# Half-precision node tables for the one-hot selection matrices of the window pass, with edge keys scaled on the scalar engine

A Trainium2 kernel in raw Bass, reviewed for correctness before it was run.

## The reference

~~~python
import numpy as np
import jax
import jax.numpy as jnp
def _softmax(x, axis=-1):
    return jax.nn.softmax(x, axis=axis)
def _gelu(x):
    return jax.nn.gelu(x, approximate=True)
def _silu(x):
    return jax.nn.silu(x)
def _sigmoid(x):
    return jax.nn.sigmoid(x)
def _layernorm(x, axis=-1, eps=1e-05):
    m = jnp.mean(x, axis=axis, keepdims=True)
    v = jnp.var(x, axis=axis, keepdims=True)
    return (x - m) / jnp.sqrt(v + eps)
def _scatter_add(tgt, idx, src, axis=0):
    return tgt.at[idx].add(src)
def _segment_sum(src, seg, n):
    return jax.ops.segment_sum(src, seg, n)
kernel_name = 'mk_gnn_preln_d2_gnn_r64_64d637'
def setup_inputs(seed: int=0):
    np.random.seed(seed)
    _w = jnp.asarray
    def _rec_inputs():
        import jax
        import jax.numpy as jnp
        _gk = jax.random.key(seed)
        x = -0.0005121 + 1.001 * jax.random.normal(jax.random.fold_in(_gk, 1), (100000, 64), jnp.float32)
        src = jax.random.randint(jax.random.fold_in(_gk, 2), (50000,), 0, 100000, jnp.int32)
        dst = jax.random.randint(jax.random.fold_in(_gk, 3), (50000,), 0, 100000, jnp.int32)
        _o = jnp.argsort(dst, stable=True)
        src = src[_o]
        dst = dst[_o]
        edge_attr_32 = -5.16925e-05 + 1.00005 * jax.random.normal(jax.random.fold_in(_gk, 13), (50000, 32), jnp.float32)
        edge_weight = jax.random.uniform(jax.random.fold_in(_gk, 15), (50000,), jnp.float32, 0.0, 0.999999)
        return (x, src, dst, edge_attr_32, edge_weight)
    x, src, dst, edge_attr_32, edge_weight = _rec_inputs()
    def _L0_gnn_setup():
        import jax, jax.numpy as jnp
        import numpy as np
        N_NODES = 50000
        N_EDGES = 12500
        D_IN = 64
        D_OUT = 64
        key = jax.random.key(seed)
        k_feat, k_src, k_dst, k_ew, k_wn, k_bn, k_ws = jax.random.split(key, 7)
        feat = jax.random.normal(k_feat, (N_NODES, D_IN), dtype=jnp.float32)
        src = jax.random.randint(k_src, (N_EDGES,), 0, N_NODES, dtype=jnp.int64)
        dst = jax.random.randint(k_dst, (N_EDGES,), 0, N_NODES, dtype=jnp.int64)
        edge_weight = jax.random.uniform(k_ew, (N_EDGES,), dtype=jnp.float32)
        W_neigh = jax.random.normal(k_wn, (D_IN, D_OUT), dtype=jnp.float32) / np.sqrt(D_IN)
        b_neigh = jax.random.normal(k_bn, (D_OUT,), dtype=jnp.float32) * 0.01
        W_self = jax.random.normal(k_ws, (D_OUT, D_IN), dtype=jnp.float32) / np.sqrt(D_IN)
        return {'feat': feat, 'src': src, 'dst': dst, 'edge_weight': edge_weight, 'W_neigh': W_neigh, 'b_neigh': b_neigh, 'W_self': W_self}
    _L0_gnn_all = _L0_gnn_setup()
    _L0_gnn_in = {k: v for k, v in _L0_gnn_all.items() if k in ('W_neigh', 'b_neigh', 'W_self')}
    del _L0_gnn_all
    def _L1_gnn_setup():
        import jax, jax.numpy as jnp
        import numpy as np
        N_NODES = 100000
        N_EDGES = 50000
        EDGE_OUT = 32
        HID = 128
        NODE_OUT = 64
        N_GRAPHS = 16
        key = jax.random.key(seed)
        ks = jax.random.split(key, 9)
        x = jax.random.normal(ks[0], (N_NODES, 64), dtype=jnp.float32)
        edge_index = jax.random.randint(ks[1], (2, N_EDGES), 0, N_NODES, dtype=jnp.int64)
        edge_attr = jax.random.normal(ks[2], (N_EDGES, EDGE_OUT), dtype=jnp.float32)
        u = jax.random.normal(ks[3], (N_GRAPHS, 1), dtype=jnp.float32)
        batch = jnp.sort(jax.random.randint(ks[4], (N_NODES,), 0, N_GRAPHS, dtype=jnp.int64))
        d_in = 3 * EDGE_OUT + 1
        W1 = jax.random.normal(ks[5], (d_in, HID), dtype=jnp.float32) / np.sqrt(d_in)
        b1 = jnp.zeros((HID,), dtype=jnp.float32)
        W2 = jax.random.normal(ks[6], (HID, NODE_OUT), dtype=jnp.float32) / np.sqrt(HID)
        b2 = jnp.zeros((NODE_OUT,), dtype=jnp.float32)
        return {'x': x, 'edge_index': edge_index, 'edge_attr': edge_attr, 'u': u, 'batch': batch, 'W1': W1, 'b1': b1, 'W2': W2, 'b2': b2}
    _L1_gnn_all = _L1_gnn_setup()
    _L1_gnn_in = {k: v for k, v in _L1_gnn_all.items() if k in ('u', 'W1', 'b1', 'W2', 'b2')}
    del _L1_gnn_all
    return {'x': x, 'src': src, 'dst': dst, 'edge_attr_32': edge_attr_32, 'edge_weight': edge_weight, 'L0_gnn_W_neigh': _L0_gnn_in['W_neigh'], 'L0_gnn_b_neigh': _L0_gnn_in['b_neigh'], 'L0_gnn_W_self': _L0_gnn_in['W_self'], 'L1_gnn_u': _L1_gnn_in['u'], 'L1_gnn_W1': _L1_gnn_in['W1'], 'L1_gnn_b1': _L1_gnn_in['b1'], 'L1_gnn_W2': _L1_gnn_in['W2'], 'L1_gnn_b2': _L1_gnn_in['b2']}
def reference(x, src, dst, edge_attr_32, edge_weight, L0_gnn_W_neigh, L0_gnn_b_neigh, L0_gnn_W_self, L1_gnn_u, L1_gnn_W1, L1_gnn_b1, L1_gnn_W2, L1_gnn_b2):
    import jax
    import jax.numpy as jnp
    def _L0_gnn_ref(feat, src, dst, edge_weight, W_neigh, b_neigh, W_self):
        import jax, jax.numpy as jnp
        import numpy as np
        N_NODES = 50000
        N_EDGES = 12500
        D_IN = 64
        D_OUT = 64
        msg = feat[src] * edge_weight[:, None]
        agg = jax.ops.segment_sum(msg, dst, num_segments=feat.shape[0])
        neigh_feat = agg @ W_neigh + b_neigh
        self_feat = feat @ W_self.T
        return neigh_feat + self_feat
    def _L1_gnn_ref(x, edge_index, edge_attr, u, batch, W1, b1, W2, b2):
        import jax, jax.numpy as jnp
        import numpy as np
        N_NODES = 100000
        N_EDGES = 50000
        EDGE_OUT = 32
        HID = 128
        NODE_OUT = 64
        N_GRAPHS = 16
        N = x.shape[0]
        row = edge_index[0]
        seg_sum = jax.ops.segment_sum(edge_attr, row, num_segments=N)
        seg_max = jax.ops.segment_max(edge_attr, row, num_segments=N)
        cnt = jax.ops.segment_sum(jnp.ones((edge_attr.shape[0], 1), edge_attr.dtype), row, num_segments=N)
        seg_mean = seg_sum / jnp.maximum(cnt, 1.0)
        seg_max = jnp.where(cnt > 0, seg_max, 0.0)
        h = jnp.concatenate([seg_sum, seg_max, seg_mean, u[batch]], axis=1)
        h = jax.nn.relu(h @ W1 + b1)
        return h @ W2 + b2
    edge_index = jnp.stack([src, dst])
    batch0 = jnp.zeros((100000,), jnp.int32)
    h = jnp.maximum(_layernorm(x, axis=-1), 0.0)
    x = x + _L0_gnn_ref(h, src, dst, edge_weight, L0_gnn_W_neigh, L0_gnn_b_neigh, L0_gnn_W_self)
    h = jnp.maximum(_layernorm(x, axis=-1), 0.0)
    x = x + _L1_gnn_ref(h, edge_index, edge_attr_32, L1_gnn_u, batch0, L1_gnn_W1, L1_gnn_b1, L1_gnn_W2, L1_gnn_b2)
    return x
_drawn_inputs = setup_inputs
def setup_inputs(seed=0):
    import zlib
    import numpy as np
    out = dict(_drawn_inputs(seed))
    spreads = {'L1_gnn_b1': (0.0, 0.1), 'L1_gnn_b2': (0.0, 0.1)}
    factors = {'L0_gnn_b_neigh': 6.786}
    for name, (base, spread) in spreads.items():
        noise = np.random.default_rng([zlib.crc32(name.encode()), seed]).standard_normal(out[name].shape)
        drawn = base * np.exp(spread * noise) if base else spread * noise
        out[name] = jnp.asarray(drawn.astype(out[name].dtype))
    for name, factor in factors.items():
        out[name] = (out[name] * factor).astype(out[name].dtype)
    return out
~~~

## The kernel before

This version passed the check below.

Parts that the change does not touch are left out, as marked.

~~~python
import math
from collections import deque
from contextlib import ExitStack
import concourse.bass as bass
from concourse import mybir
F32 = mybir.dt.float32
BF16 = mybir.dt.bfloat16
F16 = mybir.dt.float16
I32 = mybir.dt.int32
U32 = mybir.dt.uint32
ALU = mybir.AluOpType
ACT = mybir.ActivationFunctionType
AX = mybir.AxisListType.X
P = 128
GT = 8
DIGIT = 32
FLT_MAX = 3.4028234663852886e38
EPS = 1e-5
class Own:
    def __init__(self, sem, paced):
        self.sem, self.paced, self.done, self.n, self.at, self.per = sem, paced, 0, 0, None, 0
    def fold(self):
        self.done += self.n
        self.at, self.n = None, 0
    def loop(self, i, per):
        self.fold()
        self.at, self.per = i, per
    def end(self, trips):
        assert self.n == self.per, (self.n, self.per)
# ... lines 30 to 48 left out
def graph_layers(nc, x, src, dst, attr, weight, w_neigh, b_neigh, w_self, u, w1, b1, w2, b2, out):
    N, D = x.shape
    E, DE = attr.shape
    HID = w1.shape[1]
    KU = 3 * DE
    FT = E // P
    TAIL = E - FT * P
    NW = -(-N // P)
    LASTN = N - (NW - 1) * P
    NG = 2 * (-(-(FT + 1) // (2 * GT)))
    NT = NG * GT
    FG = FT // GT
    RT = FT - FG * GT
    MG = FG + 1
    RE = DE + 1
    PARTS = 3
    KEY = PARTS * D // 2
    RM = KEY + 1
    LANES = DIGIT * DIGIT
    WG = -(-NW // GT)
    NWP = WG * GT
    WF = (N // P) // GT
    WR = N // P - WF * GT
    MEAN = -(-E * P // N)
    CH = min(P, -(-(MEAN + 4 * math.isqrt(MEAN)) // 32) * 32)
    SL = CH
    HALF = GT // 2
    SB = max(n for n in range(GT, P + 1, GT) if NWP % n == 0)
    NB = NWP // SB
# ... lines 78 to 80 left out
    with ctx:
        def sb(name, shape, dt=F32):
            return ctx.enter_context(nc.sbuf_tensor(name, shape, dt))
        def sem(name):
            return ctx.enter_context(nc.semaphore(name))
        def dram(name, shape, dt=F32):
            return nc.dram_tensor(name, shape, dt, kind="Internal").ap()
        ROWS = E + P + 48
# ... lines 89 to 135 left out
        CODES = ("win", "dst")
# ... lines 137 to 172 left out
        RX = 8
# ... lines 174 to 192 left out
        ZC = 12
        ZW = SL * NWP * RE // (P * ZC)
# ... lines 195 to 198 left out
        XA = SB * RE // (GT * D)
        XR = XA + ZW // (GT * D)
        xs = [arena[:, SB * RE + b * GT * D:SB * RE + (b + 1) * GT * D].rearrange("p (k c) -> p k c", k=GT) for b in range(XA)]
        xs += [zeros[:, b * GT * D:(b + 1) * GT * D].rearrange("p (k c) -> p k c", k=GT) for b in range(XR - XA)]
        left = [sb(f"left{b}", [SB, SL]) for b in range(2)]
        order = sb("order", [SB, SL])
        order_i = sb("order_i", [SB, SL], I32)
        place_i = sb("place_i", [SB, SL], I32)
        slots = [sb(f"slots{b}", [SB, SL], BF16) for b in range(2)]
        key_s = sb("key_s", [SB, SL])
        flags = [sb(f"flags{b}", [SB, 3, SL]) for b in range(2)]
        run_n = sb("run_n", [SB, SL])
        last_k = sb("last_k", [SB, SL])
        win_n = sb("win_n", [SB, NB], I32)
        win_ok = sb("win_ok", [SB, NB])
        end_n = sb("end_n", [SL, NWP])
        ps_all = ctx.enter_context(nc.psum_tensor("ps", [P, 8 * 512], F32))
        ps = [ps_all[:, 512 * n:512 * n + 512] for n in range(8)]
        paced = {e: sem(f"paced_{e}") for e in ("sp", "pool", "act", "dve", "pe")}
        owns = {e: Own(sem(f"own_{e}"), paced[e] if e in ("pool", "act") else None) for e in ("pool", "act", "dve", "pe")}
        def own_waits(eng, name):
            owns[name].eng = eng
            return owns[name]
        def over_steps(eng, n, step):
            step(0, 0, 1)
            with eng.Fori(0, n // 2 - 1) as i:
                for b in (1, 0):
                    step(i * 2 + (2 - b), b, i + (2 - b))
            step(n - 1, 1, n // 2)
        TRIPS = NG // 2
# ... lines 229 to 250 left out
        def place_dve(dve, own, r, hg, numbers, weights, sums_of, centre, keep, scale_of, spread_of):
# ... lines 252 to 277 left out
            def begins(g, was_scanned):
# ... lines 279 to 282 left out
                nc.vector.tensor_tensor(begin4[b][:, :, :].rearrange("p m (q l) -> p (m q) l", l=DIGIT),
                                        begin_all[b][:, :, 0:GT].rearrange("p l k -> p k l"),
                                        lane_of[:, :, :].rearrange("p m q -> p (m q)").unsqueeze(2).to_broadcast([P, GT, DIGIT]),
                                        ALU.mult).then_inc(r["begin"], 1)
            def looked(g):
                dve.wait_ge(r["look"], g + 1)
# ... lines 289 to 304 left out
            def indexed(g, was_guarded):
                at = slice(g * GT, g * GT + GT)
                dve.wait_ge(own.sem, was_guarded)
                nc.vector.scalar_tensor_tensor(idx_win[:, at], pos_g[:, :], 0.0, trash[:, at], ALU.max, ALU.min).then_inc(r["idx"], 1)
            def place(g):
                placed(based(looked(g)))
# ... lines 311 to 530 left out
        def wide(a):
            return a.unsqueeze(2).to_broadcast([P, GT, D])
        def split(own, part, value, left):
            own(nc.vector.tensor_copy(part[:, :, 0, :], value))
            own(nc.vector.tensor_tensor(left, value, part[:, :, 0, :], ALU.subtract))
# ... lines 536 to 539 left out
        LAG = 4
        NODES_AHEAD = 7
# ... lines 542 to 574 left out
        EARLY = RX
        FIRST_BESIDE = EARLY
# ... lines 577 to 579 left out
        SORT_AT = [EARLY + 1 + 5 * n for n in range(NB)]
        SORT_END = [at + 5 for at in SORT_AT]
# ... lines 582 to 597 left out
        RING = 4
# ... lines 599 to 601 left out
        XW, CW, AW, FW = GT * D, GT * RM, GT * RE, 2 * 3 * SL
        KC = CH + 1
# ... lines 604 to 609 left out
        SW = GT * SL // 2
        s_in = [flat[0:SL, RING * (XW + CW + AW + FW) + b * SW:RING * (XW + CW + AW + FW) + (b + 1) * SW].bitcast(BF16)
                for b in range(RING)]
        taken = [RING * (XW + CW + AW + FW + SW)]
        def part_of(tile, parts, *shape):
            size = math.prod(shape)
            at = taken[0]
            taken[0] += size
            piece = tile[0:parts, at:at + size]
            if len(shape) == 1:
                return piece
            return piece.rearrange("p (k c) -> p k c", k=shape[0])
        pick = [part_of(flat, P, GT * P // 2).bitcast(BF16).rearrange("p (k c) -> p k c", k=GT) for _ in range(2)]
        c0_row = part_of(flat, P, GT * D // 2).bitcast(BF16).rearrange("p (k c) -> p k c", k=GT)
        c0_one = part_of(flat, P, SL // 2).bitcast(BF16)
        c0_sum = part_of(flat, P, D)
        bias_left = part_of(flat, P, D)
        node_n = part_of(flat, P, GT, P)
        bias_part = part_of(flat, P, KEY).bitcast(BF16).rearrange("p (n c) -> p n c", n=PARTS)
        assert taken[0] <= NT * RE
        taken[0] = 0
        perm = part_of(arena, SL, GT * SL)
        sums, tops, means = (part_of(arena, P, 2 * SL) for _ in range(3))
        hid = part_of(arena, P, GT * SL)
        v_left = part_of(arena, SL, GT, D)
        v_part = [parts_of(part_of(arena, SL, GT, KEY)) for _ in range(2)]
        sel = [part_of(arena, SL, GT * P // 2).bitcast(BF16).rearrange("p (k c) -> p k c", k=GT) for _ in range(2)]
        assert taken[0] <= 2 * SB * RE
        o_bank, pp_bank, z_bank, v_bank = (0, 1), 3, (4, 5, 6, 7), 2
        z_all = ps_all[:, 4 * 512:8 * 512].rearrange("p (q c) -> p q c", c=512)
        zq_ps = z_all[:, :, 0:2 * SL]
        w = {n: sem(f"win_{n}") for n in ("perm", "pp", "u", "z", "hid", "v_ps", "high",
                                          "left", "mid", "v", "sel", "pick", "picked", "o_ps", "y")}
        summed_out = [sem(f"win_summed_out{b}") for b in range(RING)]
        ch_loaded = [sem(f"win_ch_loaded{b}") for b in range(RING)]
        a_loaded = [sem(f"win_a_loaded{b}") for b in range(RING)]
        def nth(g):
            return g // RING + 1
        BY_SYNC = GT - 2
        def load_group(pool, g):
            b = g % RING
            pool.dma_start(a_in[b][0:SL, :, :], win_rows[:, g * GT:g * GT + GT, :]).then_inc(a_loaded[b], 16)
            pool.dma_start(s_in[b][:, :], slot_d[g * GT:g * GT + GT, :].rearrange("w s -> (w s)").unsqueeze(0)
                           .to_broadcast([SL, GT * SL])).then_inc(a_loaded[b], 16)
            for q in range(4):
                two = flag_d[g * HALF + q].rearrange("f h s -> (f h s)")
                pool.dma_start(f_in[b][DE * q:DE * q + DE, :, :].rearrange("p f s -> p (f s)"),
                               two.unsqueeze(0).to_broadcast([DE, 3 * 2 * SL])).then_inc(a_loaded[b], 16)
        with nc.Block() as block:
            @block.sync
            def _(sp):
# ... lines 661 to 673 left out
                sp.dma_start(b1c[:, :], b1.rearrange("(p o) -> p o", o=1)).then_inc(loaded["weights"], 16)
                sp.dma_start(u0[:, :], u[0:1, :].to_broadcast([P, 1])).then_inc(loaded["weights"], 16)
                sp.dma_start(w2_sb[:, :], w2).then_inc(loaded["weights"], 16)
                sp.dma_start(b2b[:, :], b2.unsqueeze(0).to_broadcast([P, D])).then_inc(loaded["weights"], 16)
                sp.dma_start(bnb[:, :], b_neigh.unsqueeze(0).to_broadcast([P, D])).then_inc(loaded["weights"], 16)
                attr_pt = attr[0:FT * P, :].rearrange("(p t) c -> p t c", p=P)
                step_t = 4 * GT
# ... lines 681 to 703 left out
                def store(n):
                    kind, g = steps[n]
                    sp.wait_ge(ln["kept"], n + 1)
                    if kind == "node":
                        if g == WG - 1:
# ... lines 709 to 720 left out
                def take(n):
                    if n >= 1:
                        sp.wait_ge(srt["k_ps"], n)
                    sp.dma_start(kb[:, :, :], win_rows[:, n * SB:n * SB + SB, :]).then_inc(key_in, 16)
                def sorted_rows(n):
                    sp.wait_ge(srt["sorted"], n + 1)
                    sp.dma_start(slot_d[n * SB:n * SB + SB, :], slots[n % 2][:, :]).then_inc(order_out[n % 2], 16)
                    for f in range(3):
                        sp.dma_start(pairs_of(n, f),
# ... lines 730 to 738 left out
                for n in range(NB):
                    sp.dma_start(win_n[:, n:n + 1],
                                 starts_d[1, n * SB:n * SB + SB].rearrange("(p o) -> p o", o=1)).then_inc(loaded["counts"], 16)
                sp.wait_ge(made["starts"], 1)
                sp.dma_start(starts_d[0, :].rearrange("(p l) -> p l", p=DIGIT), start_i["dst"][:, :]).then_inc(starts_out, 16)
                sp.wait_ge(starts_out, 16)
                sp.dma_start(starts[:, :, :], starts_d.unsqueeze(0)).then_inc(loaded["starts"], 16)
                for n in range(first_tail, len(steps) + LAG):
                    if n >= LAG:
# ... lines 748 to 757 left out
                for b in range(XR):
                    sp.wait_ge(xs_out[b], 16 * (len(range(b, WG, XR)) + (b == (WG - 1) % XR)))
                for b in range(2):
                    sp.wait_ge(msg_out[b], 16 * (len(range(b, MG, 2)) + (b == FG % 2)))
# ... lines 762 to 767 left out
            def _(pool):
# ... lines 769 to 822 left out
                    gather(g)
                pool.wait_ge(zeroed, 16 * ZC)
                pool.wait_ge(loaded["attr"], 16 * (-(-FT // (4 * GT)) + 1))
                pool.wait_ge(made["rows"], 1)
                for t in range(FT + 1):
                    if t % GT == 0:
                        pool.wait_ge(r_win["idx"], t // GT + 1)
                    scatter(t)
                pool.wait_ge(made["srcs"], 1)
                for g in range(EARLY, MG):
                    gather(g)
                pool.wait_ge(win_sent, 16 * (FT + 1))
                own(nc.gpsimd.iota(node_n[:, :, :], [[P, GT], [1, P]], base=0, channel_multiplier=0,
                                   allow_small_or_imprecise_dtypes=True))
                pool.wait_ge(order_out[0], 64)
                for g in range(RING):
                    load_group(pool, g)
                pool.wait_ge(made["starts"], 4)
                with pool.If(pool.value_load(unsorted_i[0:1, 0:1], min_val=0, max_val=1) > 0):
                    pool.wait_ge(r_dst["idx"], NG)
                    pool.wait_ge(made["messages"], 1)
                    def resend(g, n_in, count, parts):
                        pool.wait_ge(again_in, n_in)
                        nc.gpsimd.tensor_copy(idx_st[:, :], idx_msg[:, g * GT:g * GT + GT]).then_inc(again_own, 1)
                        pool.wait_ge(again_own, g + 1)
                        for k, part in enumerate(parts):
# ... lines 849 to 861 left out
            def _(dve):
# ... lines 863 to 899 left out
                def sums_of(n):
# ... lines 901 to 907 left out
                    else:
                        dve.wait_ge(x_here[g % RX], g // RX * 16 * GT + 16 * min(GT, FT + 1 - g * GT))
                        rows_x = xg[g % RX]
                    summed[n] = own.note(nc.vector.tensor_reduce(stat[b][:, 0, :], rows_x[:, :, :], AX, ALU.add))
                def centre(n):
# ... lines 913 to 920 left out
                    nc.vector.scalar_tensor_tensor(xc[b][:, :, :], wide(stat[b][:, 0, :]), -1.0 / D, rows_x[:, :, :],
                                                   ALU.mult, ALU.add).then_inc(ln["centred"], 1)
                def spread_of(n):
                    if n is None:
# ... lines 925 to 927 left out
                def scale_of(n, back):
# ... lines 929 to 934 left out
                    if kind == "node":
                        nc.vector.reciprocal(stat[b][:, 2, :], stat[b][:, 3, :]).then_inc(ln["scale"], 1)
                    else:
                        inverse[n] = own.note(nc.vector.reciprocal(stat[b][:, 2, :], stat[b][:, 3, :]))
# ... lines 939 to 984 left out
                def keep_low(n):
# ... lines 986 to 988 left out
                    dve.wait_ge(own.sem, middle[n])
                    nc.vector.tensor_tensor(part[:, :, 2, :], rest[:, :, :], part[:, :, 1, :], ALU.subtract).then_inc(ln["kept"], 1)
                def numbers(g):
                    return [step_of[st] for st in beside_rank[g]] or [None, None]
# ... lines 993 to 1005 left out
                dve.sem_inc(hg["rows"], 1)
                dve.wait_ge(hg["base"], 1)
                own(nc.vector.tensor_scalar(unsorted_f[:, :], ps[6][0:DIGIT, 1:2], 1.0, None, ALU.min))
                own(nc.vector.tensor_copy(row_base[:, :], ps[6][0:DIGIT, 0:1]))
# ... lines 1010 to 1017 left out
                def sort_batch(n):
                    b = n % 2
                    f = flags[b]
                    dve.wait_ge(srt["k_ps"], n + 1)
                    done = own.note(nc.vector.scalar_tensor_tensor(left[0][:, :], k_ps[b], float(P), iota_n[0:SB, 0:SL],
                                                                   ALU.mult, ALU.add))
# ... lines 1024 to 1059 left out
                    own.note(nc.vector.tensor_scalar(f[:, 1, :], f[:, 1, :], FLT_MAX, None, ALU.mult))
                    run = own.note(nc.vector.tensor_tensor_scan(run_n[:, :], f[:, 0, :], ones[0:SB, 0:SL], 0.0, ALU.mult, ALU.add))
                    yield
                    ended = own.note(nc.vector.tensor_copy(last_k[:, SL - 1:SL], key_s[:, SL - 1:SL]))
                    dve.wait_ge(own.sem, run)
                    nc.vector.reciprocal(f[:, 2, :], run_n[:, :]).then_inc(srt["sorted"], 1)
                    yield
                    dve.wait_ge(own.sem, ended)
                    nc.vector.tensor_scalar(last_k[:, :], last_k[:, :], win_ok[:, n:n + 1], -1.0, ALU.mult,
                                            ALU.add).then_inc(srt["end"], 1)
                def ends(n):
                    dve.wait_ge(srt["e_ps"], n + 1)
                    nc.vector.tensor_copy(end_n[:, n * SB:n * SB + SB], z_ps).then_inc(srt["kept"], 1)
                dve.wait_ge(loaded["counts"], 16 * NB)
                own(nc.vector.tensor_scalar(win_ok[:, :], win_n[:, :], float(SL), None, ALU.is_le))
                def c0_rows():
                    own(nc.vector.tensor_copy(bias_part[:, 0, :], c0b[:, :]))
                    own(nc.vector.tensor_tensor(bias_left[:, :], c0b[:, :], bias_part[:, 0, :], ALU.subtract))
                    own(nc.vector.tensor_copy(bias_part[:, 1, :], bias_left[:, :]))
                    own(nc.vector.tensor_tensor(bias_part[:, 2, :], bias_left[:, :], bias_part[:, 1, :], ALU.subtract))
                    own(nc.vector.tensor_scalar(c0_sum[:, :], bias_part[:, 0, :], ident[:, 0:1], -1.0, ALU.mult, ALU.mult))
                    for n in range(1, PARTS):
                        own(nc.vector.tensor_scalar(bias_left[:, :], bias_part[:, n, :], ident[:, n:n + 1], -1.0, ALU.mult, ALU.mult))
                        own(nc.vector.tensor_tensor(c0_sum[:, :], c0_sum[:, :], bias_left[:, :], ALU.add))
                    own(nc.vector.tensor_copy(c0_row[0:PARTS, :, :], c0_sum[0:PARTS, :].unsqueeze(1).to_broadcast([PARTS, GT, D])))
                    own(nc.vector.memset(c0_one[0:PARTS, :], 1.0))
                def bias_row():
                    own(nc.vector.tensor_copy(bias_part[:, 0, :], biasb[:, :]))
                    own(nc.vector.tensor_tensor(bias_left[:, :], biasb[:, :], bias_part[:, 0, :], ALU.subtract))
                    own(nc.vector.tensor_copy(bias_part[:, 1, :], bias_left[:, :]))
                    own(nc.vector.tensor_tensor(bias_part[:, 2, :], bias_left[:, :], bias_part[:, 1, :], ALU.subtract))
                    for c in range(2):
                        own(nc.vector.memset(pick[c][CH:KC, :, :], 1.0))
                    for b in range(RING):
                        own(nc.vector.tensor_copy(chunk_p[b][CH:KC, :, :, :],
                                                  bias_part[CH:KC, :, :].unsqueeze(1).to_broadcast([1, GT, PARTS, D])))
                def longest_count():
                    dve.wait_ge(loaded["starts"], 16)
                    own(nc.vector.tensor_tensor(counts[:, 0, :], starts[:, 0, 1:NW + 1], starts[:, 0, 0:NW], ALU.subtract))
# ... lines 1099 to 1105 left out
                LAST = len(steps) - 1
                sort = iter(())
                for kind, g in tail_steps:
# ... lines 1109 to 1128 left out
                    next(sort, None)
                    spread_of(n)
                    next(sort, None)
                    keep_low(n - LAG)
                    next(sort, None)
                    if kind == "edge" and g == SORT_END[-1] + 2:
                        ends(NB - 1)
                    if kind == "edge" and g == SORT_AT[0] + 1:
                        dve.wait_ge(win_sent, 16 * (FT + 1))
                        c0_rows()
                    if kind == "edge" and g == SORT_AT[0] + 2:
                        bias_row()
                    if kind == "edge" and g == SORT_AT[0] + 3:
                        longest_count()
                scale_of(LAST, 1)
                weigh(LAST - 1)
                kept_of(LAST - LAG)
                relu_of(LAST - 1)
                kept_of(LAST - 3)
                kept_of(LAST - 2)
                sums_of(LAST)
                centre(LAST)
                spread_of(LAST)
                scale_of(LAST + 1, 1)
                weigh(LAST)
# ... lines 1154 to 1164 left out
            def _(pe):
# ... lines 1166 to 1175 left out
                def project(n):
# ... lines 1177 to 1179 left out
                    if kind == "node" and g >= 1:
                        pe.wait_ge(ln["kept"], step_of["node", g - 1] + 1)
                    if kind == "edge" and g >= 2:
                        pe.wait_ge(ln["kept"], step_of["edge", g - 2] + 1)
                    for k in range(4):
                        last = nc.tensor.matmul(bank[:, P * k:P * k + P], hT[n % 2][:, k, :], weights[:, :],
# ... lines 1186 to 1192 left out
                def beside(g, first):
                    if g == 4 and first:
                        pe.wait_ge(loaded["weights"], 16 * 15)
                        pe.wait_ge(made["hbias"], 1)
                        nc.tensor.matmul(ps[2][:, 0:D], ws_raw[:, :, :].rearrange("p a c -> p (a c)"), ident[0:D, 0:D],
                                         start=True, stop=True).then_inc(made["wsT_ps"], 1)
                        nc.tensor.matmul(ps[3][:, 0:D], hrelu_b[:, :], w2_sb[:, :], start=True, stop=True).then_inc(made["c0_ps"], 1)
                    if g == FIRST_BESIDE and first:
                        pe.wait_ge(made["c0"], 1)
# ... lines 1202 to 1206 left out
                nc.tensor.matmul(ps[6][0:DIGIT, 1:2], ones[:, 0:DIGIT], falls[:, :],
                                 start=True, stop=True).then_inc(hg["base"], 1)
                def keys_of(n):
                    pe.wait_ge(key_in, 16 * (n + 1))
                    if n >= 2:
                        pe.wait_ge(srt["taken"], n - 1)
                    nc.tensor.matmul(k_ps[n % 2], kb[:, :, DE], ident[0:SL, 0:SL], start=True, stop=True).then_inc(srt["k_ps"], 1)
                pe.wait_ge(made["starts"], 1)
                for kind, g in tail_steps:
                    step(step_of[kind, g])
                    if kind == "edge" and g in SORT_END:
                        n = SORT_END.index(g)
                        pe.wait_ge(srt["end"], n + 1)
                        if n >= 1:
                            pe.wait_ge(srt["kept"], n)
                        nc.tensor.matmul(z_ps, last_k[:, :], ident[0:SB, 0:SB], start=True, stop=True).then_inc(srt["e_ps"], 1)
                    if kind == "edge" and g == SORT_AT[0] - 1:
                        keys_of(0)
                    if kind == "edge" and g - 3 in SORT_AT[:-1]:
                        keys_of(SORT_AT.index(g - 3) + 1)
                LAST = len(steps) - 1
# ... lines 1228 to 1231 left out
                project(LAST)
                pe.wait_ge(srt["kept"], NB)
                pe.wait_ge(made["starts"], 4)
                pe.wait_ge(ln["kept"], len(steps))
                with pe.If(pe.value_load(unsorted_i[0:1, 0:1], min_val=0, max_val=1) > 0):
                    rank_pe(pe, r_dst)
# ... lines 1238 to 1240 left out
            def _(act):
# ... lines 1242 to 1258 left out
                def relu(n):
# ... lines 1260 to 1262 left out
                    b = n % 2
                    act.wait_ge(ln["scale"], g + 1)
                    act.wait_ge(ln["h"], n)
                    if n >= 2:
# ... lines 1267 to 1270 left out
                def turned(n):
# ... lines 1272 to 1275 left out
                    nc.scalar.activation(hT[n % 2][:, :, :], hT_of[n % 2][:, :].rearrange("p (k c) -> p k c", c=P),
                                         ACT.Copy).then_inc(ln["hT"], 1)
                def step(n):
                    square(n)
# ... lines 1280 to 1290 left out
                LAST = len(steps) - 1
# ... lines 1292 to 1306 left out
        with nc.Block() as block:
            @block.sync
            def _(sp):
                at = [sp.alloc_register(f"at{k}") for k in range(BY_SYNC)]
                for g in range(WG):
                    b = g % RING
                    sp.reg_load(at, starts[0:1, 0, g * GT:g * GT + BY_SYNC])
                    if g >= RING:
                        sp.wait_ge(w["picked"], g - RING + 1)
                    for k in range(BY_SYNC):
                        sp.dma_start(chunk[b][0:CH, k, :], message[bass.ds(sp.snap(at[k]), CH), :]).then_inc(ch_loaded[b], 16)
            @block.gpsimd
            def _(pool):
# ... lines 1320 to 1328 left out
                STORE_LAG = 6
# ... lines 1330 to 1338 left out
                for b in range(RING):
                    pool.wait_ge(summed_out[b], 16 * (len(range(b, WG, RING)) + (b == (WG - 1) % RING)))
            @block.vector
            def _(dve):
                own = own_waits(dve, "dve")
                def permute(g):
                    dve.wait_ge(a_loaded[g % RING], nth(g) * (16 * 6))
                    if g >= 1:
                        dve.wait_ge(w["pp"], g)
                    nc.vector.tensor_scalar(perm[:, :], s_in[g % RING][:, :], row_n[0:SL, 0:1], None,
                                            ALU.is_equal).then_inc(w["perm"], 1)
                def scans(g):
                    f = f_in[g % RING]
                    data = ps[pp_bank][:, 0:2 * SL]
                    dve.wait_ge(w["pp"], g + 1)
                    if g >= 1:
                        dve.wait_ge(w["z"], g)
                    summed = own.note(nc.vector.tensor_tensor_scan(sums[:, :], f[:, 0, :], data, 0.0, ALU.mult, ALU.add))
                    topped = own.note(nc.vector.tensor_tensor_scan(tops[:, :], f[:, 1, :], data, 0.0, ALU.min, ALU.max))
                    dve.wait_ge(own.sem, summed)
                    nc.vector.tensor_tensor(means[:, :], sums[:, :], f[:, 2, :], ALU.mult).then_inc(w["u"], 1)
                    dve.wait_ge(own.sem, topped)
                def select(g):
                    if g >= 2:
                        dve.wait_ge(w["o_ps"], g - 1)
                    nc.vector.tensor_tensor(sel[g % 2][:, :, :], iota_n[0:SL, :].unsqueeze(1).to_broadcast([SL, GT, P]),
                                            end_n[:, g * GT:g * GT + GT].unsqueeze(2).to_broadcast([SL, GT, P]),
                                            ALU.is_equal).then_inc(w["sel"], 1)
                def picks(g):
                    b, c = g % RING, g % 2
                    n = min(GT, NW + GT - g * GT)
                    dve.wait_ge(ch_loaded[b], nth(g) * (16 * GT))
                    if g >= 2:
                        dve.wait_ge(w["picked"], g - 1)
                    nc.vector.scalar_tensor_tensor(pick[c][0:CH, :, :], chunk[b][0:CH, :, KEY].unsqueeze(2).to_broadcast([CH, GT, P]),
                                                   float(g * GT * P), node_n[0:CH, :, :],
                                                   ALU.subtract, ALU.is_equal).then_inc(w["pick"], 1)
                def value_left(g):
                    dve.wait_ge(w["high"], g + 1)
                    if g >= 1:
                        dve.wait_ge(w["v"], g)
                    nc.vector.tensor_tensor(v_left[:, :, :], ps[v_bank][0:SL, :].rearrange("p (k c) -> p k c", c=D),
                                            v_part[g % 2][:, :, 0, :],
                                            ALU.subtract).then_inc(w["left"], 1)
                def value_low(g):
                    dve.wait_ge(w["mid"], g + 1)
                    nc.vector.tensor_tensor(v_part[g % 2][:, :, 2, :], v_left[:, :, :], v_part[g % 2][:, :, 1, :],
                                            ALU.subtract).then_inc(w["v"], 1)
                permute(0)
                scans(0)
# ... lines 1389 to 1402 left out
            def _(pe):
# ... lines 1404 to 1427 left out
                def outer(g):
                    pe.wait_ge(w["hid"], g + 1)
                    if g >= 1:
                        pe.wait_ge(w["left"], g)
                    nc.tensor.matmul(ps[v_bank][0:SL, :], c0_one[0:PARTS, :], c0_row[0:PARTS, :, :].rearrange("p k c -> p (k c)"),
                                     start=True, stop=False)
# ... lines 1434 to 1437 left out
                def neighbours(g):
                    b, c = g % RING, g % 2
                    pe.wait_ge(w["pick"], g + 1)
                    if g >= 2:
                        pe.wait_ge(w["y"], g - 1)
                    for k in range(GT):
                        for n in range(PARTS):
                            last = nc.tensor.matmul(ps[o_bank[c]][:, D * k:D * k + D], pick[c][0:KC, k, :], chunk_p[b][0:KC, k, n, :],
                                                    start=(k == 0 and n == 0), stop=False)
                    last.then_inc(w["picked"], 1)
                def edges(g):
                    c = g % 2
                    pe.wait_ge(w["sel"], g + 1)
                    pe.wait_ge(w["v"], g + 1)
                    for k in range(GT):
                        for n in range(PARTS):
                            last = nc.tensor.matmul(ps[o_bank[c]][:, D * k:D * k + D], sel[c][:, k, :], v_part[c][:, k, n, :],
                                                    start=False, stop=(k == GT - 1 and n == PARTS - 1))
                    last.then_inc(w["o_ps"], 1)
                permute(0)
                for g in range(WG):
# ... lines 1459 to 1468 left out
            def _(act):
                def finish(g):
                    b = g % RING
                    act.wait_ge(w["o_ps"], g + 1)
                    if g >= RING:
                        act.wait_ge(summed_out[b], 16 * (g // RING))
                    nc.scalar.activation(y[b][:, :, :], ps[o_bank[g % 2]][:, :].rearrange("p (k c) -> p k c", c=D),
                                         ACT.Copy).then_inc(w["y"], 1)
                def relu(g):
                    act.wait_ge(w["z"], g + 1)
                    if g >= 1:
                        act.wait_ge(w["v_ps"], g)
                    nc.scalar.activation(hid[:, :].rearrange("p (q c) -> p q c", q=4), zq_ps, ACT.Relu,
                                         bias=hbias[:, :]).then_inc(w["hid"], 1)
                def value_high(g):
                    act.wait_ge(w["v_ps"], g + 1)
                    if g >= 2:
                        act.wait_ge(w["o_ps"], g - 1)
                    nc.scalar.activation(v_part[g % 2][:, :, 0, :], ps[v_bank][0:SL, :].rearrange("p (k c) -> p k c", c=D), ACT.Copy).then_inc(w["high"], 1)
                def value_mid(g):
                    act.wait_ge(w["left"], g + 1)
                    nc.scalar.activation(v_part[g % 2][:, :, 1, :], v_left[:, :, :], ACT.Copy).then_inc(w["mid"], 1)
                at = [act.alloc_register(f"act_at{k}") for k in range(GT - BY_SYNC)]
                def fetch(g):
                    b = g % RING
                    act.reg_load(at, starts[0:1, 0, g * GT + BY_SYNC:g * GT + GT])
                    if g >= RING:
                        act.wait_ge(w["picked"], g - RING + 1)
                    for k in range(BY_SYNC, GT):
                        act.dma_start(chunk[b][0:CH, k, :],
                                      message[bass.ds(act.snap(at[k - BY_SYNC]), CH), :]).then_inc(ch_loaded[b], 16)
                for g in range(RING):
                    fetch(g)
                for g in range(WG):
                    if g >= 1:
                        value_mid(g - 1)
                    relu(g)
                    if g >= 2:
                        finish(g - 2)
                    value_high(g)
                    if g >= 1 and g + RING - 1 < WG:
                        fetch(g + RING - 1)
                value_mid(WG - 1)
                finish(WG - 2)
                finish(WG - 1)
        more = {n: sem(f"more_{n}") for n in ("longest", "in", "near", "pick", "ps", "y", "out")}
        over = {n: sem(f"over_{n}") for n in ("in", "row", "out", "dve", "pe")}
        taken[0] = 0
        far = part_of(xg_all, P, RM)
        far_o = part_of(xg_all, P, D)
        far_a = part_of(xg_all, P, RE)
        far_near = part_of(xg_all, P, 1)
        far_pick = part_of(xg_all, P, P)
        far_pen = part_of(xg_all, P, P)
        far_all = part_of(xg_all, P, 4, P)
# ... lines 1524 to 1533 left out
        TILE_D, TILE_P, WIN_D, WIN_P = 28, 10, 13, 3
        with nc.Block() as block:
# ... lines 1536 to 1584 left out
            def _(sp):
                def body(at, v, size, count):
                    sp.dma_start(far[0:CH, :], message[bass.ds(at, CH), :]).then_inc(more["in"], 16)
                    sp.dma_start(far_o[0:size, :], out[bass.ds(v * P, size), :]).then_inc(more["in"], 16)
                    sp.wait_ge(more["y"], count)
# ... lines 1590 to 1609 left out
            def _(dve):
                own = own_waits(dve, "dve")
                def body(at, v, size, count):
                    dve.wait_ge(more["in"], count * 32)
                    nc.vector.tensor_tensor(far_near[0:CH, :], far[0:CH, KEY:RM], first_of[0:CH, bass.ds(v, 1)],
                                            ALU.subtract).then_inc(more["near"], 1)
                    dve.wait_ge(more["near"], count)
                    nc.vector.tensor_scalar(far_pick[0:CH, 0:P // 2].bitcast(BF16), iota_n[0:CH, :], far_near[0:CH, 0:1], None,
# ... lines 1618 to 1701 left out
_INS = ['x', 'src', 'dst', 'edge_attr_32', 'edge_weight', 'L0_gnn_W_neigh', 'L0_gnn_b_neigh', 'L0_gnn_W_self',
        'L1_gnn_u', 'L1_gnn_W1', 'L1_gnn_b1', 'L1_gnn_W2', 'L1_gnn_b2']
_OUTS = [((100000, 64), 'float32')]
def kernel(**inputs):
# ... lines 1706 to 1711 left out
    for name in _INS:
        a = _np.ascontiguousarray(inputs[name])
        arrays[f"in_{name}_dram"] = a
        args.append(nc.dram_tensor(f"in_{name}_dram", a.shape, _mybir.dt.from_np(a.dtype), kind="ExternalInput").ap())
    for i, (shape, dtype) in enumerate(_OUTS):
        dt = _mybir.dt.from_np(_np.dtype(dtype))
        args.append(nc.dram_tensor(f"out_{i}_dram", shape, dt, kind="ExternalOutput").ap())
# ... lines 1719 to 1722 left out
~~~

## The change

The window pass builds two one-hot matrices per group by comparing node numbers, and both comparisons ran on fp32 operands. This version keeps the node table, the window-end table and the per-edge keys as fp16 numbers in units of 1/64. Each key or end is stored twice, so that the innermost step is one and the vector engine can use its 16-bit mode. The scalar engine shifts and scales the edge keys of the coming group, and the vector engine fills the node table beside the sort instead of the GPSIMD engine.

~~~diff
--- before.py
+++ after.py
@@ -13,8 +13,9 @@
 AX = mybir.AxisListType.X
 P = 128
 GT = 8
 DIGIT = 32
+NODE_UNIT = 1.0 / 64
 FLT_MAX = 3.4028234663852886e38
 EPS = 1e-5
 class Own:
     def __init__(self, sem, paced):
@@ -210,9 +211,9 @@
         run_n = sb("run_n", [SB, SL])
         last_k = sb("last_k", [SB, SL])
         win_n = sb("win_n", [SB, NB], I32)
         win_ok = sb("win_ok", [SB, NB])
-        end_n = sb("end_n", [SL, NWP])
+        end_2 = sb("end_2", [SL, NWP, 2], F16)
         ps_all = ctx.enter_context(nc.psum_tensor("ps", [P, 8 * 512], F32))
         ps = [ps_all[:, 512 * n:512 * n + 512] for n in range(8)]
         paced = {e: sem(f"paced_{e}") for e in ("sp", "pool", "act", "dve", "pe")}
         owns = {e: Own(sem(f"own_{e}"), paced[e] if e in ("pool", "act") else None) for e in ("pool", "act", "dve", "pe")}
@@ -623,9 +624,10 @@
         c0_row = part_of(flat, P, GT * D // 2).bitcast(BF16).rearrange("p (k c) -> p k c", k=GT)
         c0_one = part_of(flat, P, SL // 2).bitcast(BF16)
         c0_sum = part_of(flat, P, D)
         bias_left = part_of(flat, P, D)
-        node_n = part_of(flat, P, GT, P)
+        node_h = part_of(flat, P, GT * P // 2).bitcast(F16).rearrange("p (k h t) -> p k h t", k=GT, t=2)
+        near_2 = [part_of(flat, P, GT).bitcast(F16).rearrange("p (k t) -> p k t", t=2) for _ in range(2)]
         bias_part = part_of(flat, P, KEY).bitcast(BF16).rearrange("p (n c) -> p n c", n=PARTS)
         assert taken[0] <= NT * RE
         taken[0] = 0
         perm = part_of(arena, SL, GT * SL)
@@ -638,9 +640,9 @@
         o_bank, pp_bank, z_bank, v_bank = (0, 1), 3, (4, 5, 6, 7), 2
         z_all = ps_all[:, 4 * 512:8 * 512].rearrange("p (q c) -> p q c", c=512)
         zq_ps = z_all[:, :, 0:2 * SL]
         w = {n: sem(f"win_{n}") for n in ("perm", "pp", "u", "z", "hid", "v_ps", "high",
-                                          "left", "mid", "v", "sel", "pick", "picked", "o_ps", "y")}
+                                          "left", "mid", "v", "sel", "near", "pick", "picked", "o_ps", "y")}
         summed_out = [sem(f"win_summed_out{b}") for b in range(RING)]
         ch_loaded = [sem(f"win_ch_loaded{b}") for b in range(RING)]
         a_loaded = [sem(f"win_a_loaded{b}") for b in range(RING)]
         def nth(g):
@@ -831,10 +833,8 @@
                 pool.wait_ge(made["srcs"], 1)
                 for g in range(EARLY, MG):
                     gather(g)
                 pool.wait_ge(win_sent, 16 * (FT + 1))
-                own(nc.gpsimd.iota(node_n[:, :, :], [[P, GT], [1, P]], base=0, channel_multiplier=0,
-                                   allow_small_or_imprecise_dtypes=True))
                 pool.wait_ge(order_out[0], 64)
                 for g in range(RING):
                     load_group(pool, g)
                 pool.wait_ge(made["starts"], 4)
@@ -1068,9 +1068,10 @@
                     nc.vector.tensor_scalar(last_k[:, :], last_k[:, :], win_ok[:, n:n + 1], -1.0, ALU.mult,
                                             ALU.add).then_inc(srt["end"], 1)
                 def ends(n):
                     dve.wait_ge(srt["e_ps"], n + 1)
-                    nc.vector.tensor_copy(end_n[:, n * SB:n * SB + SB], z_ps).then_inc(srt["kept"], 1)
+                    nc.vector.tensor_scalar(end_2[:, n * SB:n * SB + SB, :], z_ps.unsqueeze(2).to_broadcast([SL, SB, 2]),
+                                            NODE_UNIT, None, ALU.mult).then_inc(srt["kept"], 1)
                 dve.wait_ge(loaded["counts"], 16 * NB)
                 own(nc.vector.tensor_scalar(win_ok[:, :], win_n[:, :], float(SL), None, ALU.is_le))
                 def c0_rows():
                     own(nc.vector.tensor_copy(bias_part[:, 0, :], c0b[:, :]))
@@ -1082,8 +1083,12 @@
                         own(nc.vector.tensor_scalar(bias_left[:, :], bias_part[:, n, :], ident[:, n:n + 1], -1.0, ALU.mult, ALU.mult))
                         own(nc.vector.tensor_tensor(c0_sum[:, :], c0_sum[:, :], bias_left[:, :], ALU.add))
                     own(nc.vector.tensor_copy(c0_row[0:PARTS, :, :], c0_sum[0:PARTS, :].unsqueeze(1).to_broadcast([PARTS, GT, D])))
                     own(nc.vector.memset(c0_one[0:PARTS, :], 1.0))
+                def node_table():
+                    for k in range(GT):
+                        own(nc.vector.tensor_scalar(node_h[:, k, :, :].rearrange("p h t -> p (h t)"), iota_n[:, :],
+                                                    float(k * P), NODE_UNIT, ALU.add, ALU.mult))
                 def bias_row():
                     own(nc.vector.tensor_copy(bias_part[:, 0, :], biasb[:, :]))
                     own(nc.vector.tensor_tensor(bias_left[:, :], biasb[:, :], bias_part[:, 0, :], ALU.subtract))
                     own(nc.vector.tensor_copy(bias_part[:, 1, :], bias_left[:, :]))
@@ -1137,8 +1142,9 @@
                         dve.wait_ge(win_sent, 16 * (FT + 1))
                         c0_rows()
                     if kind == "edge" and g == SORT_AT[0] + 2:
                         bias_row()
+                        node_table()
                     if kind == "edge" and g == SORT_AT[0] + 3:
                         longest_count()
                 scale_of(LAST, 1)
                 weigh(LAST - 1)
@@ -1360,20 +1366,21 @@
                     dve.wait_ge(own.sem, topped)
                 def select(g):
                     if g >= 2:
                         dve.wait_ge(w["o_ps"], g - 1)
-                    nc.vector.tensor_tensor(sel[g % 2][:, :, :], iota_n[0:SL, :].unsqueeze(1).to_broadcast([SL, GT, P]),
-                                            end_n[:, g * GT:g * GT + GT].unsqueeze(2).to_broadcast([SL, GT, P]),
+                    nc.vector.tensor_tensor(sel[g % 2][:, :, :].rearrange("p k (h t) -> p k h t", t=2),
+                                            node_h[0:SL, 0:1, :, :].to_broadcast([SL, GT, P // 2, 2]),
+                                            end_2[:, g * GT:g * GT + GT, :].unsqueeze(2).to_broadcast([SL, GT, P // 2, 2]),
                                             ALU.is_equal).then_inc(w["sel"], 1)
                 def picks(g):
-                    b, c = g % RING, g % 2
-                    n = min(GT, NW + GT - g * GT)
-                    dve.wait_ge(ch_loaded[b], nth(g) * (16 * GT))
+                    c = g % 2
+                    dve.wait_ge(w["near"], g + 1)
                     if g >= 2:
                         dve.wait_ge(w["picked"], g - 1)
-                    nc.vector.scalar_tensor_tensor(pick[c][0:CH, :, :], chunk[b][0:CH, :, KEY].unsqueeze(2).to_broadcast([CH, GT, P]),
-                                                   float(g * GT * P), node_n[0:CH, :, :],
-                                                   ALU.subtract, ALU.is_equal).then_inc(w["pick"], 1)
+                    nc.vector.tensor_tensor(pick[c][0:CH, :, :].rearrange("p k (h t) -> p k h t", t=2),
+                                            node_h[0:CH, :, :, :],
+                                            near_2[c][0:CH, :, :].unsqueeze(2).to_broadcast([CH, GT, P // 2, 2]),
+                                            ALU.is_equal).then_inc(w["pick"], 1)
                 def value_left(g):
                     dve.wait_ge(w["high"], g + 1)
                     if g >= 1:
                         dve.wait_ge(w["v"], g)
@@ -1496,10 +1503,19 @@
                         act.wait_ge(w["picked"], g - RING + 1)
                     for k in range(BY_SYNC, GT):
                         act.dma_start(chunk[b][0:CH, k, :],
                                       message[bass.ds(act.snap(at[k - BY_SYNC]), CH), :]).then_inc(ch_loaded[b], 16)
+                def near(g):
+                    b = g % RING
+                    act.wait_ge(ch_loaded[b], nth(g) * (16 * GT))
+                    if g >= 2:
+                        act.wait_ge(w["pick"], g - 1)
+                    nc.scalar.activation(near_2[g % 2][0:CH, :, :],
+                                         chunk[b][0:CH, :, KEY].unsqueeze(2).to_broadcast([CH, GT, 2]),
+                                         ACT.Copy, bias=-float(g * GT * P) * NODE_UNIT, scale=NODE_UNIT).then_inc(w["near"], 1)
                 for g in range(RING):
                     fetch(g)
+                near(0)
                 for g in range(WG):
                     if g >= 1:
                         value_mid(g - 1)
                     relu(g)
@@ -1507,8 +1523,10 @@
                         finish(g - 2)
                     value_high(g)
                     if g >= 1 and g + RING - 1 < WG:
                         fetch(g + RING - 1)
+                    if g + 1 < WG:
+                        near(g + 1)
                 value_mid(WG - 1)
                 finish(WG - 2)
                 finish(WG - 1)
         more = {n: sem(f"more_{n}") for n in ("longest", "in", "near", "pick", "ps", "y", "out")}
~~~

## The check

The check is the build for the chip, then a run in the instruction-level simulator with its race detector on. The run must end, and the outputs must be finite and agree with the reference within bounds. The ways it can end:

A. it passes
B. a data race: two accesses to the same memory (SBUF, PSUM or DRAM) that nothing orders, a PSUM bank conflict among them
C. a semaphore race: a wait that different increments can meet, or an increment or clear that is not ordered with a wait and can change what the wait sees
D. deadlock or hang: instructions wait on each other for ever, whether the build finds the cycle, the simulator stops, or the run times out
E. NaN or inf turns up in an output or on the way
F. wrong values: finite, but they differ from the reference by more than the check allows
G. a read of memory that was never written or still holds another tile's data, or an access out of bounds
H. the build refuses the kernel: no space, an operand or instruction that the hardware rules do not allow, or a check of the builder such as low-precision accumulation
I. the chip stops the program with an error

## The review, before the run

Sizes: GT=8, CH=SL=96, NW=782, WG=98, NWP=784, SB=112, NB=7, KEY=96.

**Numerics.** `node_h` holds (128k+n)/64 with 128k+n ≤ 1023, and fp16 has 11 significant bits, so every entry is exact. `near` computes key/64 − 16g. The scale is a power of two and the bias an integer, so the fp32 value is exact.
- Keys outside the group reach about 100000/64 = 1563, far below the fp16 limit. Unscaled keys could have overflowed.
- Distances above 2048 units round, but stay at 2048 or more in magnitude and cannot match an entry below 1024.
- `end_2` holds −1/64 for "none", which matches nothing. `node_h[0:SL, 0:1]` is 0..127 over 64, the old `iota_n` in the new unit.

**Immediate bias on `ACT.Copy`.** The new `near` depends on `bias=-float(g * GT * P) * NODE_UNIT` being applied. The Trainium skill (ScalarE: Activation LUTs) gives func(scale·in + bias) with immediates allowed. If Copy dropped the bias, every group after the first would lose its neighbours.

**Shapes.** `near_2` is 8 words, 16 halves, viewed as [8,2]. The broadcast operands `near_2` and `end_2` have free dims [2,8],[0,64],[1,2]. The Trainium skill (DVE: scalar operands) describes the tensor-tensor layout as three 3-D patterns, so three free dims should fit. Slicing to size one and broadcasting is already done with `u[0:1, :].to_broadcast([P, 1])`.

**Space.** `flat` falls from 12624 to 12128 words of 13200. `end_2` takes the same 3136 bytes per partition as `end_n`.

**`node_h` and the moved `bias_part`.** Both overlay edge rows that the scatter reads. `c0_rows` runs after `dve.wait_ge(win_sent, 16 * (FT + 1))`, and `node_table` runs one edge step later on the same engine. Removing the GPSIMD iota leaves its `win_sent` wait in place before `load_group`. Readers are in the next block, as for the old table.

**`near_2`.** ACT writes it and DVE reads it after `dve.wait_ge(w["near"], g + 1)`. Reuse after two groups waits for `w["pick"]` ≥ g−1, which is `picks(g-2)` complete. There are 98 increments, one before the loop and 97 inside, for 98 waits.

**`chunk`.** Each slot gets six SP and two ACT DMAs, 8·16 = 128 per round, and ACT waits for `nth(g) * (16 * GT)`. PE reads `chunk_p` after pick, which follows near, which follows that wait. The next DMA into the slot waits for `picked` ≥ g+1, which implies that `near(g)` has read the keys. No increment of the next round can reach the present wait.

**Deadlock.** `picks(g)` now depends on the end of ACT trip g−1: `value_high(g-1)`, `fetch(g+2)`, then `near(g)`.
- On PE, `neighbours(g)` already waited for `y` ≥ g−1, so for `finish(g-2)`, which follows `value_high(g-1)` on ACT. From g=2 on, `outer(g-1)` therefore already had to precede it.
- The pick wait in `near(g+1)` is already implied by `fetch(g+3)` waiting for `picked` ≥ g. At the end, where no fetch remains, `picks(g-1)` needs `near(g-1)` and `picked` ≥ g−2, besides what DVE issues before it.
- DVE must issue `scans(g-1)` and `value_left(g-2)` before `picks(g)`. Its loop is left out, but `scans(0)` precedes it, and an order that issues both before `picks(g)` meets this need.

**`ends`.** It still waits for `e_ps`, reads `z_ps` with an inner broadcast and signals `kept` once per batch. PE's reuse of the bank is unchanged.

**Also clear.** `pick` and `sel` keep their reuse waits, and row CH of `pick` stays at one. All operands start at partition 0. `near` adds one semaphore.

Least trusted: the new ACT-to-DVE dependency, because the DVE issue order is not shown, together with the immediate bias on Copy. Neither yields a concrete failure.

Chances: A 0.86, B 0.01, C 0.01, D 0.03, E 0.01, F 0.04, G 0.01, H 0.03, I 0.00.

Forecast: A

## The result

The version passed the check. It also gave the right result on a Trainium2 chip.

## An earlier try

An earlier version of this change produced NaN or inf:

~~~text
NonfiniteError: rows has 38528 nonfinite elements, 39.19270833333333%
~~~

From that version to this one:

~~~diff
--- before.py
+++ after.py
@@ -8,18 +8,19 @@
 F16 = mybir.dt.float16
 I32 = mybir.dt.int32
 U32 = mybir.dt.uint32
 ALU = mybir.AluOpType
 ACT = mybir.ActivationFunctionType
 AX = mybir.AxisListType.X
 P = 128
 GT = 8
 DIGIT = 32
+NODE_UNIT = 1.0 / 64
 FLT_MAX = 3.4028234663852886e38
 EPS = 1e-5
 class Own:
     def __init__(self, sem, paced):
         self.sem, self.paced, self.done, self.n, self.at, self.per = sem, paced, 0, 0, None, 0
     def fold(self):
         self.done += self.n
         self.at, self.n = None, 0
     def loop(self, i, per):
@@ -827,20 +828,18 @@
                 pool.wait_ge(made["rows"], 1)
                 for t in range(FT + 1):
                     if t % GT == 0:
                         pool.wait_ge(r_win["idx"], t // GT + 1)
                     scatter(t)
                 pool.wait_ge(made["srcs"], 1)
                 for g in range(EARLY, MG):
                     gather(g)
                 pool.wait_ge(win_sent, 16 * (FT + 1))
-                own(nc.gpsimd.iota(node_h[:, :, :, :], [[P, GT], [2, P // 2], [1, 2]], base=0, channel_multiplier=0,
-                                   allow_small_or_imprecise_dtypes=True))
                 pool.wait_ge(order_out[0], 64)
                 for g in range(RING):
                     load_group(pool, g)
                 pool.wait_ge(made["starts"], 4)
                 with pool.If(pool.value_load(unsorted_i[0:1, 0:1], min_val=0, max_val=1) > 0):
                     pool.wait_ge(r_dst["idx"], NG)
                     pool.wait_ge(made["messages"], 1)
                     def resend(g, n_in, count, parts):
                         pool.wait_ge(again_in, n_in)
@@ -1064,32 +1063,37 @@
                     ended = own.note(nc.vector.tensor_copy(last_k[:, SL - 1:SL], key_s[:, SL - 1:SL]))
                     dve.wait_ge(own.sem, run)
                     nc.vector.reciprocal(f[:, 2, :], run_n[:, :]).then_inc(srt["sorted"], 1)
                     yield
                     dve.wait_ge(own.sem, ended)
                     nc.vector.tensor_scalar(last_k[:, :], last_k[:, :], win_ok[:, n:n + 1], -1.0, ALU.mult,
                                             ALU.add).then_inc(srt["end"], 1)
                 def ends(n):
                     dve.wait_ge(srt["e_ps"], n + 1)
-                    nc.vector.tensor_copy(end_2[:, n * SB:n * SB + SB, :], z_ps.unsqueeze(2).to_broadcast([SL, SB, 2])).then_inc(srt["kept"], 1)
+                    nc.vector.tensor_scalar(end_2[:, n * SB:n * SB + SB, :], z_ps.unsqueeze(2).to_broadcast([SL, SB, 2]),
+                                            NODE_UNIT, None, ALU.mult).then_inc(srt["kept"], 1)
                 dve.wait_ge(loaded["counts"], 16 * NB)
                 own(nc.vector.tensor_scalar(win_ok[:, :], win_n[:, :], float(SL), None, ALU.is_le))
                 def c0_rows():
                     own(nc.vector.tensor_copy(bias_part[:, 0, :], c0b[:, :]))
                     own(nc.vector.tensor_tensor(bias_left[:, :], c0b[:, :], bias_part[:, 0, :], ALU.subtract))
                     own(nc.vector.tensor_copy(bias_part[:, 1, :], bias_left[:, :]))
                     own(nc.vector.tensor_tensor(bias_part[:, 2, :], bias_left[:, :], bias_part[:, 1, :], ALU.subtract))
                     own(nc.vector.tensor_scalar(c0_sum[:, :], bias_part[:, 0, :], ident[:, 0:1], -1.0, ALU.mult, ALU.mult))
                     for n in range(1, PARTS):
                         own(nc.vector.tensor_scalar(bias_left[:, :], bias_part[:, n, :], ident[:, n:n + 1], -1.0, ALU.mult, ALU.mult))
                         own(nc.vector.tensor_tensor(c0_sum[:, :], c0_sum[:, :], bias_left[:, :], ALU.add))
                     own(nc.vector.tensor_copy(c0_row[0:PARTS, :, :], c0_sum[0:PARTS, :].unsqueeze(1).to_broadcast([PARTS, GT, D])))
                     own(nc.vector.memset(c0_one[0:PARTS, :], 1.0))
+                def node_table():
+                    for k in range(GT):
+                        own(nc.vector.tensor_scalar(node_h[:, k, :, :].rearrange("p h t -> p (h t)"), iota_n[:, :],
+                                                    float(k * P), NODE_UNIT, ALU.add, ALU.mult))
                 def bias_row():
                     own(nc.vector.tensor_copy(bias_part[:, 0, :], biasb[:, :]))
                     own(nc.vector.tensor_tensor(bias_left[:, :], biasb[:, :], bias_part[:, 0, :], ALU.subtract))
                     own(nc.vector.tensor_copy(bias_part[:, 1, :], bias_left[:, :]))
                     own(nc.vector.tensor_tensor(bias_part[:, 2, :], bias_left[:, :], bias_part[:, 1, :], ALU.subtract))
                     for c in range(2):
                         own(nc.vector.memset(pick[c][CH:KC, :, :], 1.0))
                     for b in range(RING):
                         own(nc.vector.tensor_copy(chunk_p[b][CH:KC, :, :, :],
@@ -1133,18 +1137,19 @@
                     keep_low(n - LAG)
                     next(sort, None)
                     if kind == "edge" and g == SORT_END[-1] + 2:
                         ends(NB - 1)
                     if kind == "edge" and g == SORT_AT[0] + 1:
                         dve.wait_ge(win_sent, 16 * (FT + 1))
                         c0_rows()
                     if kind == "edge" and g == SORT_AT[0] + 2:
                         bias_row()
+                        node_table()
                     if kind == "edge" and g == SORT_AT[0] + 3:
                         longest_count()
                 scale_of(LAST, 1)
                 weigh(LAST - 1)
                 kept_of(LAST - LAG)
                 relu_of(LAST - 1)
                 kept_of(LAST - 3)
                 kept_of(LAST - 2)
                 sums_of(LAST)
@@ -1500,19 +1505,19 @@
                         act.dma_start(chunk[b][0:CH, k, :],
                                       message[bass.ds(act.snap(at[k - BY_SYNC]), CH), :]).then_inc(ch_loaded[b], 16)
                 def near(g):
                     b = g % RING
                     act.wait_ge(ch_loaded[b], nth(g) * (16 * GT))
                     if g >= 2:
                         act.wait_ge(w["pick"], g - 1)
                     nc.scalar.activation(near_2[g % 2][0:CH, :, :],
                                          chunk[b][0:CH, :, KEY].unsqueeze(2).to_broadcast([CH, GT, 2]),
-                                         ACT.Copy, bias=-float(g * GT * P)).then_inc(w["near"], 1)
+                                         ACT.Copy, bias=-float(g * GT * P) * NODE_UNIT, scale=NODE_UNIT).then_inc(w["near"], 1)
                 for g in range(RING):
                     fetch(g)
                 near(0)
                 for g in range(WG):
                     if g >= 1:
                         value_mid(g - 1)
                     relu(g)
                     if g >= 2:
                         finish(g - 2)
~~~

## Which parts matter

Each of these was run through the same check:

- the change without its part at lines 1500 to 1511 (from `for g in range(RING):`) of the kernel before: deadlocked ("DeadlockException: Deadlock detected! / simulate(): machine quiescent with 43 timeline(s) still parked — deadlock: /   core 0 I-20309: parked on SemWait { wait: SyncWait { sync_type: semaphore, id: 218, ant_name: Some("win_u"), wait_mode: sem_ge_imm, wait_value: Some(2), wait_reg: None }, receive_overhead_ns: 8 }")

## Why

The version holds because it chose a unit in which every compared number is exact or harmlessly far away in fp16, and because the new ACT-to-DVE signal is counted to match its waits.

**Range.** The earlier try kept the keys unscaled: `ACT.Copy, bias=-float(g * GT * P)).then_inc(w["near"], 1)`, into an fp16 tile. It stopped with 38528 nonfinite elements, 39.19 % of 98304. That total is 96 × 8 × 128, the shape of each `is_equal` operand in `picks` and `select`, and 38528 / 128 = 301 of the 768 entries.
- `node_h` is an unlikely source. It is the same on every partition, and 38528 is not a multiple of 96.
- The likeliest source is `near` in the last group, where the bias is −97 × 1024 = −99328, past fp16's 65504. Windows 776 to 783 hold about 5 × 64 + 16 edges, so about 16 + 80 + 96 + 96 = 288 chunk rows lie past the last edge, close to 301.
- A padding key near zero would become −inf there. In units of 1/64 the same number is about −1552.

This attribution is arithmetic. The keys of the padding rows are not shown, and the message names `rows`, the tensor beneath `near_2` and `node_h`, but not the group. The later version also scales `end_2`, and its operand has the same shape, but it is a tensor of its own. `hid`, whose printed path the change leaves alone, has the same number of elements (128 × 768), but it lies in `arena`.

**Exactness.** `node_h` holds (128k + n)/64 with at most 10-bit numerators, and fp16 keeps 11 significant bits. `near` gives key/64 − 16g, exact before rounding to fp16, and keys inside the group stay exact. Values that round are at least 2048 units away and match nothing. Scaling only one side, or leaving the bias unscaled, would break the equality (not run).

**The signal.** `picks` waits with `dve.wait_ge(w["near"], g + 1)`. ACT signals once from `near(0)` and 97 times inside the loop, so 98 increments meet 98 waits. The run without that part deadlocked. On DVE, `permute(0)` and `scans(0)` come first, as the lines after the definitions show. `picks(0)` then has a wait that nothing can meet, so DVE cannot reach a `scans` it issues later. The printed waiter needs `win_u` ≥ 2. In the lines shown only `scans` raises that semaphore, so the waiter needs `scans(1)`. This fits `picks(0)` standing before `scans(1)` on DVE. The engine of that waiter is not printed. The run shows that the signal is needed. The passing run shows that its place at the end of each ACT trip closes no cycle.

**Reuse.** `near(g)` overwrites `near_2[g % 2]` only after `act.wait_ge(w["pick"], g - 1)`, which means `picks(g-2)` has finished. Dropping that wait would leave the overwrite unordered where no other wait implies the same order (not run).

**`chunk`.** `near` first waits `nth(g) * (16 * GT)`, that is 128 per round: six SP DMAs and two ACT DMAs of 16 each. The refill waits for `picked`, which follows `pick` and so `near`.

**`node_h` overlay.** `dve.wait_ge(win_sent, 16 * (FT + 1))` stands one edge step before `node_table()` on the same engine, so the scatter has finished with the bytes beneath. Filling the table where no wait yet shows that the scatter has finished would be a race (not run).

The evidence does not settle whether moving the table from GPSIMD to DVE was needed. It came together with the scaling, and the table has to carry the same unit.

## On a chip

The result reports a right answer on a Trainium2 chip, so correctness there does not rest on the simulator alone. Whether the fp16 comparisons really run in the vector engine's two-per-cycle mode, and whether the kernel became faster, is left open: nothing shown gives a timing.

## The review in hindsight

The forecast was right. The step that decided it was the numerics paragraph: "Keys outside the group reach about 100000/64 = 1563, far below the fp16 limit. Unscaled keys could have overflowed." That is the most likely fault of the earlier try, named before any result was shown.

The reasoning there was a little loose. In a sorted list, a chunk holds keys of its own window and the next ones. The large distances most likely come, by count, from rows past the last edge in the final group. The review gave a bound on valid keys and did not ask what those padding rows hold; the lines that fill them are left out.

The counting of `near` (98 against 98), the `chunk` refill and the `near_2` reuse all stand. The two places it trusted least, the ACT-to-DVE dependency and the immediate bias on `ACT.Copy`, were fair choices. The deadlock with that part removed shows that the first is a hard dependency, and the pass shows that both work as read.

## What to carry to other kernels

When a comparison moves from fp32 to fp16, bound every value that is stored, not only those that can match: padding rows and the last group's offset count too. The earlier try here stopped on nonfinite elements, and here a power-of-two unit on both sides of the comparison kept the matches exact while shrinking the range. Check that the values that can match fit fp16's 11 significant bits and that no rounded value can land on one of them. When work moves to another engine, count the new signal's increments against its waits and check that its place in that engine's loop closes no cycle, since a missing producer stalls the whole pipeline, as the run without it did.
